# A change to a kernel

A Trainium2 kernel in Tile. Each change is traced through the code before it is run; then its result is given, and at the end why.

## The inputs

From the reference program:

~~~python
kernel_name = 'mk_gnn_ffn_d4_gnn_r32_202eb6'
~~~

The reference program's inputs, by name, type and shape:

~~~text
x: float32 [3125, 256]
src: int32 [50000]
dst: int32 [50000]
L0_gnn_W: float32 [256, 256]
L0_gnn_att_src: float32 [4, 64]
L0_gnn_att_dst: float32 [4, 64]
L0_gnn_bias: float32 [256]
L0_ffn_router_w: float32 [8, 256]
L0_ffn_w1: float32 [8, 256, 256]
L0_ffn_b1: float32 [8, 256]
L0_ffn_w2: float32 [8, 256, 256]
L0_ffn_b2: float32 [8, 256]
L1_gnn_W1: float32 [256, 256]
L1_gnn_a1_src: float32 [4, 64]
L1_gnn_a1_dst: float32 [4, 64]
L1_gnn_W2: float32 [256, 256]
L1_gnn_a2_src: float32 [1, 256]
L1_gnn_a2_dst: float32 [1, 256]
L1_ffn_U_i: float32 [256, 256]
L1_ffn_V_i: float32 [256, 256]
L1_ffn_b_i: float32 [256]
L1_ffn_U_f: float32 [256, 256]
L1_ffn_V_f: float32 [256, 256]
L1_ffn_b_f: float32 [256]
L1_ffn_U_c: float32 [256, 256]
L1_ffn_V_c: float32 [256, 256]
L1_ffn_b_c: float32 [256]
L1_ffn_U_o: float32 [256, 256]
L1_ffn_V_o: float32 [256, 256]
L1_ffn_b_o: float32 [256]
L2_gnn_W1: float32 [256, 256]
L2_gnn_b1: float32 [256]
L2_gnn_W2: float32 [256, 256]
L2_gnn_b2: float32 [256]
L2_gnn_W3: float32 [256, 256]
L2_gnn_b3: float32 [256]
L2_ffn_Wr: float32 [256, 8]
L2_ffn_br: float32 [8]
L2_ffn_ln_g: float32 [8, 256]
L2_ffn_ln_b: float32 [8, 256]
L2_ffn_W1: float32 [8, 256, 1024]
L2_ffn_b1: float32 [8, 1024]
L2_ffn_W2: float32 [8, 1024, 256]
L2_ffn_b2: float32 [8, 256]
L3_gnn_W: float32 [256, 256]
L3_ffn_Wg: float32 [256, 8]
L3_ffn_bg: float32 [8]
L3_ffn_W1: float32 [8, 256, 512]
L3_ffn_b1: float32 [8, 512]
L3_ffn_W2: float32 [8, 512, 256]
L3_ffn_b2: float32 [8, 256]
~~~

## The kernel

This version passes the check below. Parts that the changes do not touch are left out, as marked.

~~~python
from contextlib import ExitStack
import concourse.bass as bass
import concourse.tile as tile
from concourse import mybir
from concourse.ap import dram_disjoint_views
from concourse._compat import with_exitstack
from concourse.masks import make_identity
F32 = mybir.dt.float32
I32 = mybir.dt.int32
BF16 = mybir.dt.bfloat16
FP16 = mybir.dt.float16
AF = mybir.ActivationFunctionType
ALU = mybir.AluOpType
AX = mybir.AxisListType
PSUM = bass.MemoryType.PSUM
DRAM = bass.MemoryType.DRAM
P = 128
N = 3125
NT = 25
NP = NT * P
LAST = N - (NT - 1) * P
D = 256
KD = D // P
NH, HC = 4, 64
E = 8
EP, ET = 125, 400
DUMP = NP * NP
GRP = 5
WIN, HALF = 16, 100
CAP, RUN, PICK = 384, 32, 25
RUNS = EP * ET // RUN + 1
TILES = CAP // P
SLOTS = (2 * N + E * (P - 1)) // P
# ... lines 34 to 46 left out
class Net:
    def __init__(self, ctx, tc, w, out):
# ... lines 49 to 51 left out
        dram = ctx.enter_context(tc.tile_pool(name="dram", bufs=1, space=DRAM))
# ... lines 53 to 60 left out
        self.dis = const.tile([P, NP], F32, name="dis")
# ... lines 62 to 65 left out
        self.slots = dram.tile([E * NP, D + 1], F32, name="slots")
        self.results = dram.tile([2 * NP + SLOTS * P, D], F32, name="results")
        self.after = const.tile([P, P], F32, name="after")
        nc.gpsimd.affine_select(
            out=self.after, in_=self.ones, compare_op=ALU.is_gt, fill=0.0, base=0,
            pattern=[[1, P]], channel_multiplier=-1,
        )
        self.ct = dram.tile([DUMP + P, 1], F32, name="ct")
        self.slot_views = dram_disjoint_views(self.slots, 8)
        self.result_views = dram_disjoint_views(self.results, 4)
        self.ctm = self.ct[0:DUMP, :].rearrange("(t p d) o -> p t (d o)", p=P, d=NP)
# ... lines 77 to 87 left out
    def load_row(self, pool, name, cols):
        t = pool.tile([P, cols], F32, name=name)
        self.nc.sync.dma_start(t, self.w[name].to_broadcast([P, cols]))
        return t
    def load_x(self):
# ... lines 93 to 95 left out
        for t0 in range(0, NT - 1, 6):
            rows = xin[t0 * P : (t0 + 6) * P, :]
            nc.sync.dma_start(self.x[:, t0 : t0 + 6, :], rows.rearrange("(t p) d -> p t d", p=P))
        nc.sync.dma_start(self.x[:LAST, NT - 1, :], xin[full:N, :])
    def store_x(self, t0, n):
        nc = self.nc
        whole = min(n, NT - 1 - t0)
        if whole > 0:
            rows = self.out[t0 * P : (t0 + whole) * P, :]
            nc.sync.dma_start(
                rows.rearrange("(t p) d -> p t d", p=P), self.x[:, t0 : t0 + whole, :]
# ... lines 107 to 123 stand in the diff
        for t in range(NT):
            st = pool.tile([P, 6], F32, name="bnst")
            nc.vector.bn_stats(st, src[:, t, :])
            nc.vector.bn_aggr(mv[:, t, :], st)
        ve = pool.tile([P, NT], F32, name="ve")
        nc.vector.tensor_scalar(ve, mv[:, :, 1], EPS, None, op0=ALU.add)
# ... lines 130 to 132 left out
    def normed(self, dst, src, stats, t):
        mv, rstd = stats
        self.nc.vector.tensor_scalar(
            dst, src[:, t, :], mv[:, t, 0:1], rstd[:, t : t + 1], op0=ALU.subtract, op1=ALU.mult
# ... lines 137 to 146 left out
    def edges_by_window(self, ctx, early):
# ... lines 148 to 154 left out
        picks = c.tile([EP, ET // PICK], I32, name="picks")
# ... lines 156 to 158 left out
        runs = dram.tile([RUNS, 2 * CAP], I32, name="runs")
        nc.sync.dma_start(
            runs, bass.AP(edges.tensor, edges.offset, [[2 * RUN, RUNS], [1, 2 * CAP]])
        )
        def number(name, pattern, rows=P, to=None, channel=0):
            shape = [rows] + [size for step, size in pattern]
            t = c.tile(shape, F32, name=name)
            nc.gpsimd.iota(
                t, pattern=pattern, base=0, channel_multiplier=channel,
                allow_small_or_imprecise_dtypes=True,
            )
            if to is None:
                return t
            short = to.tile(shape, FP16, name=name + "s")
# ... lines 173 to 175 left out
        base = number("base", [[WIN * HALF, 2]], HALF, channel=WIN)
        self.keys = number("keys", [[1, NT * WIN], [0, TILES]], to=keep)
        rows32 = number("rows32", [[1, 2 * WIN], [0, 2 * TILES]], to=c)
# ... lines 179 to 184 left out
        nc.vector.tensor_tensor(
            below, pickf.unsqueeze(1).to_broadcast(three),
            starts[:EP, :].unsqueeze(2).to_broadcast(three), op=ALU.is_lt,
# ... lines 188 to 190 left out
        row = c.tile([HALF, 2], I32, name="row")
        first = c.tile([HALF, 2], F32, name="first")
# ... lines 193 to 198 left out
        nc.vector.tensor_scalar(
            first, ps[:HALF, :2], float(PICK), float(-PICK), op0=ALU.mult, op1=ALU.add
        )
        nc.vector.tensor_scalar(first, first, 0.0, None, op0=ALU.max)
        nc.vector.tensor_copy(row, first)
        nc.vector.tensor_scalar(row, row, RUN.bit_length() - 1, None, op0=ALU.logical_shift_right)
        raw = c.tile([HALF, 2, CAP, 2], I32, name="raw")
        for i in range(2):
            nc.gpsimd.indirect_dma_start(
                out=raw[:, i].rearrange("p e c -> p (e c)"), out_offset=None, in_=runs,
                in_offset=bass.IndirectOffsetOnAxis(ap=row[:, i : i + 1], axis=0),
            )
        sides = [HALF, 2, CAP]
        part = c.tile(sides, I32, name="part")
# ... lines 213 to 220 left out
        for i in range(2):
            nc.vector.tensor_scalar(
                rel[:, i], rel[:, i], base[:, i : i + 1], None, op0=ALU.subtract
# ... lines 224 to 226 left out
        nc.vector.scalar_tensor_tensor(
            inside, rel, float(WIN), inside, op0=ALU.is_lt, op1=ALU.mult
        )
        key = c.tile(sides, F32, name="key")
        nc.vector.scalar_tensor_tensor(key, high, float(WIN), rel, op0=ALU.mult, op1=ALU.add)
        for t in (key, rel):
            nc.vector.scalar_tensor_tensor(t, t, 1.0, inside, op0=ALU.add, op1=ALU.mult)
            nc.vector.tensor_scalar(t, t, -1.0, None, op0=ALU.add)
        turned = []
        for name, of in (("relt", rel), ("lowt", low), ("keyt", key)):
            to = (keep if name != "relt" else c).tile([P, 2 * HALF, TILES], FP16, name=name)
            for i in range(2):
# ... lines 239 to 244 left out
                nc.scalar.copy(
                    to[:, i * HALF : (i + 1) * HALF, :],
                    pt[:, : TILES * HALF].rearrange("p (j w) -> p w j", w=HALF),
                )
            turned.append(to)
# ... lines 250 to 252 left out
        nc.vector.tensor_scalar(out, odd, 0.0, float(WIN), op0=ALU.is_ge, op1=ALU.mult)
# ... lines 254 to 258 left out
        for q0 in range(0, HALF, quarter):
            hot = c.tile(four, BF16, name=f"same{q0 // quarter % 2}")
            nc.vector.tensor_tensor(
                hot, pairs[:, q0 : q0 + quarter].unsqueeze(2).to_broadcast(four),
                rows32.unsqueeze(1).to_broadcast(four), op=ALU.is_equal,
# ... lines 264 to 276 left out
        self.left = keep.tile([1, 1], I32, name="left")
        nc.vector.tensor_scalar(
            self.left, pm[:1, :1], -1.0, float(EP * ET), op0=ALU.mult, op1=ALU.add
        )
        self.roots(c, psum)
    def roots(self, c, psum):
# ... lines 283 to 285 left out
        for t0, n in spans(4):
            pr = psum.tile([P, 512], F32, name="tabp")
            for j in range(n):
                nc.tensor.transpose(
                    pr[:, j * P : (j + 1) * P],
                    root[:, t0 + j : t0 + j + 1].to_broadcast([P, P]), self.ident,
                )
            nc.scalar.copy(self.dis[:, t0 * P : (t0 + n) * P], pr[:, : n * P])
    def table(self):
        nc = self.nc
        with ExitStack() as ctx:
# ... lines 297 to 303 left out
            for w0 in range(0, 2 * HALF, block):
                n = min(block, 2 * HALF - w0)
                cols = out.tile([P, NT, block * WIN], F32, name="cols")
                for w in range(w0, w0 + n):
                    if w % few == 0:
                        four = [P, few, P, TILES]
                        lo = lows.tile(four, BF16, name="lo")
                        nc.vector.tensor_tensor(
                            lo, self.lowt[:, w : w + few, :].unsqueeze(2).to_broadcast(four),
                            self.keys[:, :P, :].unsqueeze(1).to_broadcast(four), op=ALU.is_equal,
                        )
                    if w % two == 0:
                        four = [P, two, keys, TILES]
                        hi = hot.tile(four, BF16, name="hi")
                        nc.vector.tensor_tensor(
                            hi, self.keyt[:, w : w + two, :].unsqueeze(2).to_broadcast(four),
                            self.keys.unsqueeze(1).to_broadcast(four), op=ALU.is_equal,
# ... lines 321 to 334 left out
    def table_again(self):
        again = self.nc.values_load(self.left[0:1, 0:1], min_val=0, max_val=EP * ET)
# ... lines 337 to 339 left out
    def zero_table(self):
        nc = self.nc
        with ExitStack() as ctx:
            z = self.pool(ctx, "zero", 1).tile([P, NP], F32, name="z")
# ... lines 344 to 347 left out
    def build_table(self):
        nc = self.nc
        with ExitStack() as ctx:
# ... lines 351 to 353 left out
            si = c.tile([EP, ET], I32, name="si")
            di = c.tile([EP, ET], I32, name="di")
            nc.sync.dma_start(si, self.w["src"].rearrange("(p t) -> p t", t=ET))
            nc.sync.dma_start(di, self.w["dst"].rearrange("(p t) -> p t", t=ET))
            before = c.tile([P, P], F32, name="before")
            nc.gpsimd.affine_select(
                out=before, in_=self.ones, compare_op=ALU.is_gt, fill=0.0, base=0,
                pattern=[[-1, P]], channel_multiplier=1,
            )
            dump = c.tile([P, 1], F32, name="dump")
            nc.gpsimd.iota(
                dump, pattern=[[0, 1]], base=DUMP, channel_multiplier=1,
                allow_small_or_imprecise_dtypes=True,
# ... lines 367 to 378 left out
            for t0 in range(0, ET, 4):
# ... lines 380 to 393 left out
                if (t0 + 4) % block == 0:
                    b = slice(t0 + 4 - block, t0 + 4)
                    first = wk.tile([EP, block], F32, name="first")
# ... lines 397 to 401 left out
            for t in range(ET):
                nc.gpsimd.indirect_dma_start(
                    out=self.ct,
                    out_offset=bass.IndirectOffsetOnAxis(ap=idx[:, t : t + 1], axis=0),
                    in_=cnt[:, t : t + 1],
                    in_offset=None,
                    compute_op=ALU.add,
                )
    def degrees(self, ctx, c, wk, di):
# ... lines 411 to 413 left out
        iota = c.tile([P, P], F32, name="iota")
        nc.gpsimd.iota(
            iota, pattern=[[1, P]], base=0, channel_multiplier=0,
            allow_small_or_imprecise_dtypes=True,
# ... lines 418 to 429 left out
        for t0 in range(0, ET, eight):
            hot = []
            for part, size in zip(parts, (NT, P)):
                three = [EP, eight, size]
                to = wk.tile(three, BF16, name=f"hot{size}")
# ... lines 435 to 460 left out
    def attention_weights(self, pool, name, att, nh):
# ... lines 462 to 464 left out
        for i, a in enumerate(att):
            row = self.load_row(pool, a, D)
            prod = pool.tile([P, KD, nh, D // nh], F32, name=a + "prod")
            nc.vector.tensor_mul(
                prod.rearrange("p k h c -> p k (h c)"), wt[:, :, :D],
                row.unsqueeze(1).to_broadcast([P, KD, D]),
# ... lines 471 to 480 left out
    def prepare(self, pool, psum, name, nh, hv):
# ... lines 482 to 491 left out
        nc.vector.tensor_scalar(diag, self.ident[:nh, :nh], top, None, op0=ALU.mult)
# ... lines 493 to 495 left out
        m = most.unsqueeze(1).to_broadcast(three)
# ... lines 497 to 507 left out
        for t0, n in spans(5):
            vals = hv[:, t0 : t0 + n, :D].rearrange("p t (h c) -> p t h c", h=nh)
            nc.vector.tensor_mul(
                vals, vals,
                small[:, t0 : t0 + n, :].unsqueeze(3).to_broadcast([P, n, nh, D // nh]),
            )
        return small, source, target
    def sweep(self, ctx, name, nh, psum, source, target, begin, step, finish):
# ... lines 516 to 520 left out
        def target_rows(t0, n):
            q = qpool.tile([P, nh, wide * P], F32, name="q")
            for h in range(nh):
                pq = psum.tile([P, 512], F32, name="tp")
                for j in range(n):
                    nc.tensor.transpose(
                        pq[:, j * P : (j + 1) * P],
                        target[:, t0 + j, h : h + 1].to_broadcast([P, P]), self.ident,
# ... lines 529 to 533 left out
        for i, (t0, n) in enumerate(chunks):
# ... lines 535 to 537 left out
            for s in range(NT):
                v = []
                for h in range(nh):
                    if h % two == 0:
                        pair = vpool.tile([P, two, wide * P], F32, name="v")
                    to = pair[:, h % two, :w]
                    nc.vector.scalar_tensor_tensor(
                        to, q[:, h, :w], source[:, s, h : h + 1], cols[s],
                        op0=ALU.max, op1=ALU.mult,
                    )
                    v.append(to)
# ... lines 549 to 559 left out
    def missed(self, pool, psum, name, den, need):
# ... lines 561 to 563 left out
        nc.vector.tensor_scalar(low, den, TINY, None, op0=ALU.is_gt)
        nc.vector.tensor_scalar(low, low, -1.0, 1.0, op0=ALU.mult, op1=ALU.add)
        nc.vector.tensor_mul(low, low, need.unsqueeze(2).to_broadcast([P, NT, nh]))
        count = pool.tile([P, 1], F32, name=name + "count")
        nc.vector.tensor_reduce(count, low, AX.XY, ALU.add)
        pc = psum.tile([P, 512], F32, name="tp")
        nc.tensor.matmul(pc[:1, :1], count, self.ones[:, 0:1], start=True, stop=True)
        return pc[:1, :1]
    def attend4(self, ctx, name, psum, hv, loops, need, done, ready=None):
# ... lines 573 to 586 left out
        def step(acc, s, v):
            first, last, w = s == 0, s == NT - 1, v[0].shape[-1]
            for h in range(nh):
                r = h % 2 * HC
                nc.tensor.matmul(
                    acc[h // 2][r : r + HC, :w], hv[:, s, h * HC : (h + 1) * HC], v[h],
                    start=first, stop=last, tile_position=(0, r),
                )
            for h in range(nh):
                r = h * 32
                nc.tensor.matmul(
                    acc[2][r : r + 32, :w], small[:, s, h : h + 1].to_broadcast([P, 32]), v[h],
                    start=first, stop=last, tile_position=(0, r),
                )
        def finish(t0, n, acc):
# ... lines 602 to 616 left out
            def rows(j):
# ... lines 618 to 633 left out
            pieces = [sums]
            for j in range(n):
                more = []
                pieces.append(lambda j=j, more=more: more.extend(rows(j) or []))
                pieces += [lambda i=i, more=more: more[i]() if i < len(more) else None
                           for i in range(2)] if not loops else []
            if ready:
                pieces += ready(psum, t0, n)
            return pieces
# ... lines 643 to 671 left out
    def gnn0(self, experts):
        nc, x = self.nc, self.x
        with ExitStack() as ctx:
# ... lines 675 to 678 left out
            bad = c.tile([1, 1], I32, name="g0bad")
            with ExitStack() as inner:
                early = inner.enter_context(ExitStack())
                self.edges_by_window(inner, early)
                self.load_x()
                pc = self.pool(early, "g0proj", 1)
                pw = self.pool(early, "g0projwork", 3)
                psum = self.pool(early, "g0projps", 4, space=PSUM)
# ... lines 687 to 693 stand in the diff
                    self.normed(xn, x, stats, t)
                    xt = pw.tile([P, KD, P], F32, name="xt")
                    self.transposed(psum, xt, xn)
                    nc.vector.scalar_tensor_tensor(
                        x[:, t, :], x[:, t, :], -1.0, xn, op0=ALU.add, op1=ALU.add
                    )
# ... lines 700 to 704 left out
            def done(t, num, inv):
                rows = wk.tile([P, NH, HC], F32, name="rows")
                for h in range(NH):
                    nc.scalar.mul(rows[:, h, :], num[:, h, :], inv[:, h : h + 1])
                r = rows.rearrange("p h c -> p (h c)")
# ... lines 710 to 731 left out
    def gnn1(self):
# ... lines 733 to 735 left out
        with ExitStack() as ctx:
            c = self.pool(ctx, "g1const", 1)
            need = c.tile([P, NT], F32, name="need")
            nc.vector.tensor_scalar(need, self.deg, 1.0, None, op0=ALU.is_gt)
            bad = c.tile([1, 2], F32, name="g1bad")
            badi = c.tile([1, 1], I32, name="g1badi")
# ... lines 742 to 745 left out
            with ExitStack() as first:
                c1 = self.pool(first, "g1const1", 1)
                wk = self.pool(first, "g1work", 2)
                hv1 = c1.tile([P, NT, D + 2 * NH], F32, name="g1ahv")
                with ExitStack() as inner:
                    pc = self.pool(inner, "g1proj", 1)
                    pw = self.pool(inner, "g1projwork", 3)
                    psum = self.pool(inner, "g1projps", 4, space=PSUM)
                    wt = self.attention_weights(
                        pc, "L1_gnn_W1", [f"L1_gnn_a1_{side}" for side in ("src", "dst")], NH
                    )
                    stats = self.norm_stats(pc, x)
# ... lines 758 to 763 left out
                psum = self.pool(first, "g1aps", 2, space=PSUM)
                def between(t, num, inv):
                    rows = wk.tile([P, NH, HC], F32, name="rows")
                    for h in range(NH):
                        nc.scalar.activation(
                            rows[:, h, :], num[:, h, :], AF.Relu, scale=inv[:, h : h + 1]
                        )
                    xt = wk.tile([P, KD, P], F32, name="ht")
                    return [
                        lambda: self.transposed(psum, xt, rows.rearrange("p h c -> p (h c)")),
                        lambda: self.values(psum, xt, wt2, hv2, t),
                    ]
                missed = self.attend4(first, "g1a", psum, hv1, False, need, between)
                nc.vector.tensor_copy(bad[:, 0:1], missed)
            def done(t, num, inv):
                nc.vector.scalar_tensor_tensor(
                    x[:, t, :], num, inv, x[:, t, :], op0=ALU.mult, op1=ALU.add
# ... lines 781 to 790 left out
    def project(self, pool, psum, xt, t, wt, att, nh, hv, scores):
# ... lines 792 to 797 left out
        for a, to in ((att[0], a_src), (att[1], a_dst)):
            prod = pool.tile([P, NH, HC], F32, name="prod")
            nc.vector.tensor_mul(prod, vals, a.rearrange("p (h c) -> p h c", c=HC))
            if nh == NH:
                nc.vector.tensor_reduce(to[:, t, :], prod, AX.X, ALU.add)
            else:
                nc.vector.tensor_reduce(to[:, t, :], prod, AX.XY, ALU.add)
        nc.vector.tensor_scalar(a_src02[:, t, :], a_src[:, t, :], -0.2, None, op0=ALU.mult)
    def attend(self, ctx, name, nh, loops, hv, scores, done):
# ... lines 807 to 815 left out
        for t0, n in spans(wide):
# ... lines 817 to 819 left out
            for s in range(NT):
                off = two.tile([P, cw], F32, name="off")
                nc.vector.tensor_scalar(
                    off[:, :w], cols[s], 0.0, NEG, op0=ALU.is_equal, op1=ALU.mult
# ... lines 824 to 841 left out
            nc.vector.scalar_tensor_tensor(tv, tv, 0.2, tv, op0=ALU.mult, op1=ALU.max)
            u = one.tile([P, 2, wide, nh], F32, name="u")
            nc.vector.tensor_sub(u[:, 0, :n, :], ad, tv)
            nc.vector.scalar_tensor_tensor(
                u[:, 1, :n, :], ad, 0.2, tv, op0=ALU.mult, op1=ALU.subtract
            )
            ub = one.tile([P, 2, nh, cw], F32, name="ub")
            for side in range(2):
                for h in range(nh):
                    pt = psum.tile([P, 512], F32, name="tp")
                    for j in range(n):
                        nc.tensor.transpose(
                            pt[:, j * P : (j + 1) * P],
                            u[:, side, j, h : h + 1].to_broadcast([P, P]),
# ... lines 856 to 859 left out
            for s in range(NT):
# ... lines 861 to 872 left out
                nc.vector.scalar_tensor_tensor(vw, rw, -1.0, vw, op0=ALU.mult, op1=ALU.max)
                nc.scalar.activation(vw, vw, AF.Exp)
                nc.vector.tensor_mul(vw, vw, cols[s].unsqueeze(1).to_broadcast([P, nh, w]))
# ... lines 876 to 883 left out
            for j in range(n):
# ... lines 885 to 893 left out
                rows = two.tile([P, NH, HC], F32, name="rows")
                nc.vector.tensor_mul(
                    rows, pt[:, :, 0:HC], den.unsqueeze(2).to_broadcast([P, NH, HC])
                )
                done(t0 + j, rows)
# ... lines 899 to 903 left out
    def gnn0_general(self):
        nc, x = self.nc, self.x
        with ExitStack() as ctx:
# ... lines 907 to 910 left out
            with ExitStack() as inner:
                pc = self.pool(inner, "gen_g0proj", 1)
                pw = self.pool(inner, "gen_g0projwork", 3)
                psum = self.pool(inner, "gen_g0projps", 4, space=PSUM)
                wt = self.load_matrix(pc, "L0_gnn_W", D)
                att = [self.load_row(pc, f"L0_gnn_att_{side}", D) for side in ("src", "dst")]
                stats = self.norm_stats(pc, x)
# ... lines 918 to 924 left out
            def done(t, rows):
                r = rows.rearrange("p h c -> p (h c)")
# ... lines 927 to 934 left out
    def gnn1_general(self):
        nc, x = self.nc, self.x
        with ExitStack() as ctx:
# ... lines 938 to 942 left out
            with ExitStack() as first:
                c1 = self.pool(first, "gen_g1const1", 1)
                hv1, scores1 = self.layer_tiles(c1, "gen_g1a", NH)
                with ExitStack() as inner:
                    pc = self.pool(inner, "gen_g1proj", 1)
# ... lines 948 to 959 left out
                def between(t, rows):
                    r = rows.rearrange("p h c -> p (h c)")
# ... lines 962 to 965 left out
                self.attend(first, "gen_g1a", NH, False, hv1, scores1, between)
            def done(t, rows):
                nc.vector.tensor_add(
                    x[:, t, :], x[:, t, :], rows.rearrange("p h c -> p (h c)")
# ... lines 970 to 1007 left out
    def gcn(self, name, weights, biases, loops, experts):
        nc, x = self.nc, self.x
        with ExitStack() as ctx:
# ... lines 1011 to 1023 left out
            else:
                some = c.tile([P, NT], F32, name="some")
                nc.vector.tensor_scalar(some, self.deg, -1.0, 0.0, op0=ALU.add, op1=ALU.is_gt)
# ... lines 1027 to 1057 left out
            def add(t, acc):
                nc.vector.scalar_tensor_tensor(
                    x[:, t, :], acc, disc[:, t : t + 1], x[:, t, :], op0=ALU.mult, op1=ALU.add
# ... lines 1061 to 1065 left out
    def recurrence(self):
        nc, x = self.nc, self.x
        Q, R, NG = 4, 32, 3
        J = D // Q
        W = NG * J
        G, L = GROUPS, CHUNK
        T = G * R * L
        with ExitStack() as ctx:
# ... lines 1074 to 1077 left out
            for q in range(Q):
                row = self.w["lstm_b"][:, q].rearrange("o g j -> o (g j)")
                nc.sync.dma_start(bs[q * R : (q + 1) * R, :], row.to_broadcast([R, W]))
            pre = c.tile([P, G, L, W], F32, name="pre")
            hist = c.tile([P, G, L, KD, R], F32, name="hist")
            ends = c.tile([P, 2, G, J], F32, name="ends")
            moved = c.tile([P, 2, G, J], F32, name="moved")
            start_t = c.tile([P, 2, KD, R], F32, name="startt")
            bad = c.tile([1, 1], I32, name="bad")
# ... lines 1087 to 1094 left out
            with ExitStack() as inner:
                wk = self.pool(inner, "lprojwork", 3)
                xt = self.pool(inner, "lprojx", 1).tile([P, KD, NP], F32, name="xt")
# ... lines 1098 to 1111 left out
            with ExitStack() as inner:
# ... lines 1113 to 1115 left out
                nc.vector.memset(ends, 0.0)
                nc.vector.memset(start_t, 0.0)
                nc.vector.memset(hist[:, :, L - 1], 0.0)
                rows = [self.ident[:, q * R : (q + 1) * R] for q in range(Q)]
                def before_h(g, s):
                    pz = psum.tile([P, W], F32, name="pz", padded_shape=[P, 512])
                    quarters(pz, rows, pre[:, g, s, :], True, False)
                    return pz
                def round_():
                    first = wk.tile([P, 2, J], F32, name="first")
                    celt = wk.tile([P, KD, R], F32, name="celt")
                    nc.vector.tensor_copy(start_t[:, 0, :, 1:], hist[:, 1, L - 1, :, 0 : R - 1])
                    nc.vector.transpose(celt.rearrange("p k r -> p (k r)"), ends[:, 1, 1, :])
                    nc.vector.tensor_copy(start_t[:, 1, :, 1:], celt[:, :, 0 : R - 1])
                    for i in range(2):
                        nc.vector.transpose(
                            first[:, i, :], start_t[:, i].rearrange("p k r -> p (k r)")
                        )
                    h = [first[:, 0, :], ends[:, 0, 0, :]]
                    cell = [first[:, 1, :], ends[:, 1, 0, :]]
# ... lines 1136 to 1160 left out
                    for g in range(G):
                        for i, now in enumerate((h[g], cell[g])):
                            nc.vector.tensor_sub(moved[:, i, g, :], now, ends[:, i, g, :])
                            nc.vector.tensor_copy(ends[:, i, g, :], now)
# ... lines 1165 to 1168 left out
                nc.vector.tensor_scalar(last, last, -1.0, 1.0, op0=ALU.mult, op1=ALU.add)
                nc.vector.tensor_mul(moved, moved, moved)
                nc.vector.tensor_scalar(moved, moved, TOL * TOL, None, op0=ALU.is_le)
                nc.vector.tensor_scalar(moved, moved, -1.0, 1.0, op0=ALU.mult, op1=ALU.add)
                nc.vector.tensor_scalar(
                    moved[:, :, 1, :], moved[:, :, 1, :], last, None, op0=ALU.mult
# ... lines 1175 to 1177 left out
                pc = pst.tile([P, 512], F32, name="pc")
                nc.tensor.matmul(pc[:1, :1], count, self.ones[:, 0:1], start=True, stop=True)
                nc.vector.tensor_copy(bad, pc[:1, :1])
# ... lines 1181 to 1187 left out
            with ExitStack() as inner:
                hall = self.pool(inner, "lall", 1).tile([P, KD, NP], F32, name="hall")
# ... lines 1190 to 1196 left out
                for t in range(NT):
                    po = psum.tile([P, 512], F32, name="po")
                    for k in range(KD):
                        nc.tensor.transpose(
                            po[:, k * P : (k + 1) * P], hall[:, k, t * P : (t + 1) * P], self.ident
                        )
                    xs = x[:, t, :].rearrange("p (q k r) -> p k q r", k=KD, r=R)
                    nc.vector.tensor_add(
                        xs, xs, po[:, :D].rearrange("p (k q r) -> p k q r", k=KD, r=R)
                    )
class Experts:
    def __init__(self, net, ctx, name, hid, router, w1, b1, w2, b2, bias=None, gain=None,
                 shift=None, keep_tokens=False, weighted=True, store=False):
        self.net, self.nc, self.tc, self.name, self.hid = net, net.nc, net.tc, name, hid
        self.names = (w1, w2)
        self.own, self.keep, self.weighted, self.store = gain is not None, keep_tokens, weighted, store
        nc = self.nc
        self.ctx = ctx
        c = self.c = net.pool(ctx, name + "const", 1)
        self.router = net.load_matrix(c, router, E)
        self.bias = net.load_row(c, bias, E) if bias else None
        self.b2 = net.load(c, b2, [E, D])
        self.params = net.w[name + "_params"]
        three = [P, NT, E]
        self.logits = c.tile(three, F32, name="logits")
        self.sel = c.tile(three, F32, name="sel")
        self.pos = c.tile(three, F32, name="pos")
        self.slotf = c.tile([P, NT, 2], F32, name="slotf")
        self.sloti = c.tile([P, NT, 2], I32, name="sloti")
        self.first = c.tile([P, E], F32, name="first")
        self.upto = c.tile([P, E], F32, name="upto")
        nc.gpsimd.iota(
# ... lines 1229 to 1234 stand in the diff
            allow_small_or_imprecise_dtypes=True,
        )
        self.earlier = c.tile([P, E, E], F32, name="earlier")
        nc.vector.memset(self.earlier, 0.0)
        for e in range(1, E):
            nc.vector.memset(self.earlier[:, e, 0:e], 1.0)
    def begin(self, ctx):
        self.wk = self.net.pool(ctx, self.name + "front", 2)
        self.big = self.net.pool(ctx, self.name + "frontrows", 1)
        self.nc.vector.tensor_copy(self.upto, self.first)
    def normalized(self, src, dsts):
# ... lines 1246 to 1254 left out
        for j, x in enumerate(src):
            nc.vector.tensor_scalar(
                dsts[j], x, mv[:, j, 0:1], rstd[:, j : j + 1], op0=ALU.subtract, op1=ALU.mult
            )
    def front(self, psum, t0, n):
        nc, net, wk, x = self.nc, self.net, self.wk, self.net.x
# ... lines 1261 to 1263 left out
        def norm():
            rows = got["rows"] = self.big.tile([P, 4, 2, D + 1], F32, name="rows")
            to = [rows[:, j, 0, :D] for j in range(n)]
            if self.own:
                plain = got["plain"] = self.big.tile([P, 4, D], F32, name="plain")
                self.normalized(src, [plain[:, j, :] for j in range(n)])
                self.normalized([plain[:, j, :] for j in range(n)], to)
                got["tokens"] = [plain[:, j, :] for j in range(n)]
            else:
                self.normalized(src, to)
                got["tokens"] = to
            got["xnt"] = self.big.tile([P, 4, KD, P], F32, name="xnt")
        def turn(j):
            net.transposed(psum, got["xnt"][:, j], got["tokens"][j])
            nc.scalar.copy(got["rows"][:, j, 1, :D], got["rows"][:, j, 0, :D])
            if self.keep:
                nc.vector.tensor_add(src[j], src[j], got["tokens"][j])
        def route():
# ... lines 1282 to 1287 left out
            if self.bias is not None:
                nc.vector.tensor_add(logits, scores, self.bias.unsqueeze(1).to_broadcast(three))
            else:
                nc.vector.tensor_copy(logits, scores)
            other = logits.unsqueeze(2).to_broadcast(four)
            mine = logits.unsqueeze(3).to_broadcast(four)
# ... lines 1294 to 1296 left out
            nc.vector.tensor_mul(tied, tied, self.earlier.unsqueeze(1).to_broadcast(four))
            nc.vector.tensor_tensor(ahead, other, mine, op=ALU.is_gt)
            nc.vector.tensor_add(ahead, ahead, tied)
            nc.vector.tensor_reduce(sel, ahead, AX.X, ALU.add)
            nc.vector.tensor_scalar(sel, sel, 2.0, None, op0=ALU.is_lt)
            if t0 + n == NT:
                nc.vector.tensor_mul(sel, sel, net.real[:, ts].unsqueeze(2).to_broadcast(three))
        def place():
# ... lines 1305 to 1310 left out
            for j in range(n):
                nc.vector.tensor_add(pos[:, j, :], pr[:, j * E : (j + 1) * E], self.upto)
                nc.vector.tensor_add(
                    self.upto, self.upto, pr[:, w + j * E : w + (j + 1) * E]
                )
            far = float(2**17)
            slots = self.slotf[:, ts, :]
            q = wk.tile([P, 4, E], F32, name="q")[:, :n]
            nc.vector.scalar_tensor_tensor(q, pos, -far, sel, op0=ALU.add, op1=ALU.mult)
            nc.vector.tensor_reduce(slots[:, :, 0], q, AX.X, ALU.min)
            nc.vector.tensor_scalar(slots[:, :, 0], slots[:, :, 0], far, None, op0=ALU.add)
            q = wk.tile([P, 4, E], F32, name="q")[:, :n]
            nc.vector.tensor_mul(q, pos, sel)
            nc.vector.tensor_reduce(slots[:, :, 1], q, AX.X, ALU.max)
            nc.vector.tensor_copy(self.sloti[:, ts, :], slots)
            nc.vector.tensor_copy(got["rows"][:, :n, :, D], self.rows_to[:, ts, :])
        def send(j):
            t = t0 + j
            m = P if t < NT - 1 else LAST
            for r in range(2):
                nc.gpsimd.indirect_dma_start(
                    out=net.slot_views[(2 * t + r) % len(net.slot_views)],
                    out_offset=bass.IndirectOffsetOnAxis(ap=self.sloti[:m, t, r : r + 1], axis=0),
                    in_=got["rows"][:m, j, r, :], in_offset=None,
# ... lines 1335 to 1340 stand in the diff
        nc.vector.tensor_sub(count, self.upto, self.first)
        whole = pool.tile([P, E], I32, name="whole")
        nc.vector.tensor_scalar(whole, count, float(P - 1), None, op0=ALU.add)
        nc.vector.tensor_scalar(whole, whole, 7, None, op0=ALU.logical_shift_right)
        tiles = pool.tile([P, E], F32, name="tiles")
        nc.vector.tensor_copy(tiles, whole)
# ... lines 1347 to 1352 left out
        nc.gpsimd.iota(
            number, pattern=[[1, SLOTS]], base=0, channel_multiplier=0,
            allow_small_or_imprecise_dtypes=True,
        )
        experts = pool.tile([P, E], F32, name="experts")
        nc.gpsimd.iota(
# ... lines 1359 to 1369 stand in the diff
            last.unsqueeze(1).to_broadcast(three), op=ALU.is_ge,
        )
        expert = pool.tile([P, SLOTS], F32, name="expert")
        nc.vector.tensor_reduce(expert, past, AX.X, ALU.add)
        nc.vector.tensor_mul(past, past, tiles.unsqueeze(1).to_broadcast(three))
        start = pool.tile([P, SLOTS], F32, name="start")
        nc.vector.tensor_reduce(start, past, AX.X, ALU.add)
        nc.vector.tensor_tensor(
            past, expert.unsqueeze(2).to_broadcast(three),
            experts.unsqueeze(1).to_broadcast(three), op=ALU.is_equal,
        )
        nc.vector.tensor_mul(past, past, count.unsqueeze(1).to_broadcast(three))
        left = pool.tile([P, SLOTS], F32, name="left")
        nc.vector.tensor_reduce(left, past, AX.X, ALU.add)
        nc.vector.tensor_sub(start, number, start)
        nc.vector.scalar_tensor_tensor(
# ... lines 1386 to 1398 stand in the diff
            regs[:, :, 1], expert[0:1, :], float(2 * self.hid), None, op0=ALU.mult
        )
        nc.vector.tensor_scalar(start, start, float(P), None, op0=ALU.mult)
        nc.vector.scalar_tensor_tensor(
            start, expert, float(NP), start, op0=ALU.mult, op1=ALU.add
        )
        nc.vector.tensor_scalar(
            regs[:, :, 2], start[0:1, :], float(E * NP - P), None, op0=ALU.min
        )
        self.regs = regs
    def weights(self, pool):
# ... lines 1410 to 1412 left out
        if self.weighted:
# ... lines 1414 to 1416 left out
            nc.vector.tensor_sub(pr, self.logits, col.unsqueeze(2).to_broadcast(three))
# ... lines 1418 to 1422 left out
            nc.vector.tensor_mul(comb, comb, col.unsqueeze(2).to_broadcast(three))
        share = self.c.tile([P, NT, 2], F32, name="share")
        for r in range(2):
            mine = pool.tile(three, F32, name="mine")
            nc.vector.tensor_tensor(
                mine, self.pos, self.slotf[:, :, r : r + 1].to_broadcast(three), op=ALU.is_equal
# ... lines 1429 to 1432 left out
    def run(self):
        nc, net, tc, x = self.nc, self.net, self.tc, self.net.x
# ... lines 1435 to 1438 left out
        with ExitStack() as ctx:
            wp = net.pool(ctx, self.name + "weights", 1)
            sm = net.pool(ctx, self.name + "small", 1)
            w1 = wp.tile([P, E * KD * hid], F32, name="w1")
            w2 = wp.tile([P, E * nhc * D], F32, name="w2")
            for e in range(E):
                cut = slice(e * 2 * hid, (e + 1) * 2 * hid)
                nc.sync.dma_start(
                    w1[:, cut].rearrange("p (k o) -> p k o", k=KD),
                    net.w[self.names[0]][e].rearrange("(k p) o -> p k o", p=P),
                )
                nc.sync.dma_start(
# ... lines 1451 to 1456 stand in the diff
            xp = net.pool(inner, self.name + "x", 4)
            wk = net.pool(inner, self.name + "work", 2)
            psum = net.pool(inner, self.name + "ps", 2, space=PSUM)
            psh = net.pool(inner, self.name + "psh", 3, space=PSUM)
            pst = net.pool(inner, self.name + "pst", 2, space=PSUM)
            psy = net.pool(inner, self.name + "psy", 1, space=PSUM)
            state = {}
            def load(i):
# ... lines 1465 to 1468 left out
                at = nc.values_load(
                    self.regs[0:1, i, 2:3], SP_ONLY, min_val=0, max_val=E * NP - P,
                    skip_runtime_bounds_check_because="clamped on the chip",
                )
                rows = xp.tile([P, D + 1], F32, name="slots")
                nc.sync.dma_start(rows, net.slots[bass.ds(at, P), :])
                par = xp.tile([P, pcols], F32, name="par")
                nc.sync.dma_start(
                    par, self.params[bass.ds(e, 1), :, :].rearrange("e p c -> (e p) c")
                )
                state[i] = {"rows": rows, "par": par}
            def turn(i):
# ... lines 1481 to 1483 left out
                for k in range(KD):
                    nc.tensor.transpose(
                        pt[:, k * P : (k + 1) * P], st["rows"][:, k * P : (k + 1) * P], net.ident
# ... lines 1487 to 1496 left out
                to = st["to"] = wk.tile([P, 1], I32, name="to")
                mine = self.result_rows[:, i : i + 1]
                nc.vector.copy_predicated(mine, self.valid[:, i : i + 1], st["rows"][:, D : D + 1])
                nc.vector.tensor_copy(to, mine)
            def expand(i):
# ... lines 1502 to 1506 left out
                st["w1"] = w1[:, bass.ds(off, 2 * hid)]
                st["w2"] = w2[:, bass.ds(off, 2 * hid)]
# ... lines 1509 to 1531 left out
            def shrink(i):
                st = state.pop(i)
                py = psy.tile([P, 512], F32, name="py")
# ... lines 1535 to 1541 left out
                nc.gpsimd.indirect_dma_start(
                    out=net.result_views[i % len(net.result_views)],
                    out_offset=bass.IndirectOffsetOnAxis(ap=st["to"], axis=0),
                    in_=y, in_offset=None,
# ... lines 1546 to 1561 left out
            rp = net.pool(ctx, self.name + "results", 2)
            for t0, n in spans(3):
                got = rp.tile([P, 3, 2, D], F32, name="got")
                full = min(n, NT - 1 - t0)
                if full:
                    nc.sync.dma_start(
                        got[:, :full],
                        net.results[2 * t0 * P : 2 * (t0 + full) * P, :].rearrange(
# ... lines 1570 to 1572 left out
                if t0 + n == NT:
                    nc.sync.dma_start(
                        got[:LAST, n - 1],
                        net.results[2 * (NT - 1) * P : 2 * N, :].rearrange(
# ... lines 1577 to 1579 left out
                for j in range(n):
                    t = t0 + j
                    m = P if t < NT - 1 else LAST
                    for r in range(2):
                        nc.vector.scalar_tensor_tensor(
                            x[:m, t, :], got[:m, j, r, :], share[:m, t, r : r + 1], x[:m, t, :],
                            op0=ALU.mult, op1=ALU.add,
                        )
                if self.store:
                    net.store_x(t0, n)
@with_exitstack
def gnn_ffn_kernel(ctx: ExitStack, tc: tile.TileContext, w, out: bass.AP):
    net = Net(ctx, tc, w, out)
    with ExitStack() as part:
        f0 = Experts(
            net, part, "f0", 256, "L0_ffn_router_w", "L0_ffn_w1", "L0_ffn_b1", "L0_ffn_w2",
            "L0_ffn_b2", keep_tokens=True,
        )
        net.gnn0(f0)
        f0.run()
    net.gnn1()
    net.recurrence()
    with ExitStack() as part:
        f2 = Experts(
            net, part, "f2", 1024, "L2_ffn_Wr", "L2_ffn_W1", "L2_ffn_b1", "L2_ffn_W2", "L2_ffn_b2",
            bias="L2_ffn_br", gain="L2_ffn_ln_g", shift="L2_ffn_ln_b",
# ... lines 1606 to 1610 left out
    with ExitStack() as part:
        f3 = Experts(
            net, part, "f3", 512, "L3_ffn_Wg", "L3_ffn_W1", "L3_ffn_b1", "L3_ffn_W2", "L3_ffn_b2",
            bias="L3_ffn_bg", weighted=False, store=True,
# ... lines 1615 to 1617 left out
def laid_out(inputs):
# ... lines 1619 to 1638 left out
    ):
        a[name + "_params"] = np.concatenate([a[k] for k in parts], axis=2).transpose(1, 0, 2)
    gates = "ioc"
    quarters = (4, 64)
    for part, to in (("U", "lstm_u"), ("V", "lstm_v"), ("b", "lstm_b")):
        gate = [a[f"L1_ffn_{part}_{g}"].reshape(-1, *quarters) for g in gates]
        a[to] = np.stack(gate, axis=2)
    edges = np.stack([a["src"], a["dst"]], axis=1)
# ... lines 1647 to 1650 left out
def kernel(**inputs):
# ... lines 1652 to 1665 left out
    return r.results[0]["out"]
~~~

## The check

Each version is built for the chip and then run in the instruction-level simulator with its race detector on. The run must end, and the outputs must be finite and agree with the reference within bounds. A version can fail by a data race, a semaphore race, a deadlock, NaN or inf, wrong values, a read of memory that it has not written, or a refusal by the build. The simulator fills memory that was never written with NaN and refuses most reads of bytes that still belong to an earlier tile. Tile gives a tile its slot at its first write; tiles of one tag take their slots in the order in which the code first writes them, while other ready work may be reordered; a deadlock over slots is found when the kernel is built. The race detector takes semaphore waits and drains, with what follows from them, as order. Queue order serves between TensorE's matmuls and transposes, except in the row-tile case below; on another engine it does not order a compute instruction's write after an earlier compute instruction's read, whatever the distance. It also counts as data races, when nothing orders them, two engines on one PSUM bank and 32-partition quadrant, reads included; two matmuls from different row tiles of one tiling mode into one bank and quadrant; and two Pool instructions in which different Q7 cores both read or both write the same 16 partitions, the cores being counted from each operand's start partition. A wait on an engine's compute instruction covers its earlier compute instructions. Most reads of SBUF or PSUM bytes last written under another tensor's name are refused, padding included.

## Change 1, to the kernel above

~~~diff
--- before.py
+++ after.py
@@ -107,17 +107,11 @@
             )
         if t0 + n == NT:
             nc.sync.dma_start(self.out[(NT - 1) * P : N, :], self.x[:LAST, NT - 1, :])
-    def clear_slots(self, pool):
-        nc = self.nc
+    def open_slots(self, pool):
         z = pool.tile([P, D + 1], F32, name="z")
-        nc.vector.memset(z, 0.0)
-        nc.sync.dma_start(self.results[2 * NP : 2 * NP + P, :], z[:, :D])
-        many, pieces = E * NP // P, 8
-        rows = self.slots.rearrange("(p s r) d -> p s r d", p=P, s=pieces)
-        for s in range(pieces):
-            nc.sync.dma_start(
-                rows[:, s], z.unsqueeze(1).to_broadcast([P, many // pieces, D + 1])
-            )
+        self.nc.vector.memset(z, 0.0)
+        self.nc.sync.dma_start(self.slots[0:P, :], z)
+        self.nc.sync.dma_start(self.results[2 * NP : 2 * NP + P, :], z[:, :D])
     def norm_stats(self, pool, src):
         nc = self.nc
         mv = pool.tile([P, NT, 2], F32, name="mv")
@@ -687,7 +681,7 @@
                 wt = self.attention_weights(
                     pc, "L0_gnn_W", [f"L0_gnn_att_{side}" for side in ("src", "dst")], NH
                 )
-                self.clear_slots(pc)
+                self.open_slots(pc)
                 stats = self.norm_stats(pc, x)
                 for t in range(NT):
                     xn = pw.tile([P, D], F32, name="xn")
@@ -1229,6 +1223,11 @@
             self.first, pattern=[[NP, E]], base=0, channel_multiplier=0,
             allow_small_or_imprecise_dtypes=True,
         )
+        self.place = c.tile([P, 1], F32, name="place")
+        nc.gpsimd.iota(
+            self.place, pattern=[[0, 1]], base=0, channel_multiplier=1,
+            allow_small_or_imprecise_dtypes=True,
+        )
         self.rows_to = c.tile([P, NT, 2], F32, name="rowsto")
         nc.gpsimd.iota(
             self.rows_to, pattern=[[2 * P, NT], [1, 2]], base=0, channel_multiplier=2,
@@ -1335,6 +1334,22 @@
                 )
         pieces = [norm] + [lambda j=j: turn(j) for j in range(n)] + [route, place]
         return pieces + [lambda j=j: send(j) for j in range(n)]
+    def clear_ends(self, pool):
+        nc, net = self.nc, self.net
+        z = pool.tile([P, D + 1], F32, name="z")
+        nc.vector.memset(z, 0.0)
+        end = pool.tile([P, E], F32, name="end")
+        to = pool.tile([P, E], I32, name="ends")
+        nc.vector.tensor_scalar(end, self.first, float(NP - 1), None, op0=ALU.add)
+        nc.vector.scalar_tensor_tensor(
+            to, self.upto, self.place, end, op0=ALU.add, op1=ALU.min
+        )
+        for e in range(E):
+            nc.gpsimd.indirect_dma_start(
+                out=net.slot_views[e % len(net.slot_views)],
+                out_offset=bass.IndirectOffsetOnAxis(ap=to[:, e : e + 1], axis=0),
+                in_=z, in_offset=None,
+            )
     def schedule(self, pool):
         nc = self.nc
         count = pool.tile([P, E], F32, name="count")
@@ -1359,11 +1374,6 @@
             experts, pattern=[[1, E]], base=0, channel_multiplier=0,
             allow_small_or_imprecise_dtypes=True,
         )
-        place = pool.tile([P, 1], F32, name="place")
-        nc.gpsimd.iota(
-            place, pattern=[[0, 1]], base=0, channel_multiplier=1,
-            allow_small_or_imprecise_dtypes=True,
-        )
         past = pool.tile(three, F32, name="past")
         nc.vector.tensor_tensor(
             past, number.unsqueeze(2).to_broadcast(three),
@@ -1386,13 +1396,16 @@
             left, start, float(-P), left, op0=ALU.mult, op1=ALU.add
         )
         self.valid = self.c.tile([P, SLOTS], I32, name="valid")
-        nc.vector.tensor_scalar(self.valid, left, place, None, op0=ALU.is_gt)
+        nc.vector.tensor_scalar(self.valid, left, self.place, None, op0=ALU.is_gt)
         self.result_rows = self.c.tile([P, SLOTS], F32, name="resultrows")
         nc.gpsimd.iota(
             self.result_rows, pattern=[[P, SLOTS]], base=2 * NP, channel_multiplier=1,
             allow_small_or_imprecise_dtypes=True,
         )
         regs = self.c.tile([1, SLOTS, 4], I32, name="regs")
+        nc.vector.scalar_tensor_tensor(
+            start, expert, float(E), start, op0=ALU.is_lt, op1=ALU.mult
+        )
         nc.vector.tensor_scalar(expert, expert, float(E - 1), None, op0=ALU.min)
         nc.vector.tensor_copy(regs[:, :, 0], expert[0:1, :])
         nc.vector.tensor_scalar(
@@ -1451,6 +1464,7 @@
                     w2[:, cut].rearrange("p (k o) -> p k o", k=nhc),
                     net.w[self.names[1]][e].rearrange("(k p) o -> p k o", p=P),
                 )
+            self.clear_ends(sm)
             self.schedule(sm)
             share, comb = self.weights(sm)
             inner = ctx.enter_context(ExitStack())
~~~

### Trace

1. Inventory of the diff.
 - `clear_slots` becomes `open_slots`. It writes zeros to `slots[0:P]` and `results[2*NP:2*NP+P]` only.
 - The call in `gnn0` is renamed. Pool `pc` keeps tag `z`, [128, 257] F32.
 - `self.place`, [P, 1] F32, is a new iota in the `c` pool of each Experts.
 - `clear_ends` is new. It uses tags `z`, `end` and `ends` in the given pool, and eight indirect DMAs into `slot_views[e % 8]`.
 - The local `place` in `schedule` is removed, and `self.valid` uses `self.place`.
 - A `scalar_tensor_tensor` on `start`, [P, 56], comes before the clamp of `expert`.
 - `run` calls `self.clear_ends(sm)` before `self.schedule(sm)`.

2. Names. Does `self.place` shadow a method? `def place()` is a local function inside `front`, and `pieces` uses the bare local name. No method of that name is printed in the class. `open_slots` uses `self.nc` throughout and leaves no bare `nc`. `clear_ends` sets both `nc` and `net`.

3. Who now writes the rows that `load` reads? Before, all 8*3200 = 25600 rows were zeroed. Now the writers are `open_slots` (rows 0..127), `send` and `clear_ends`. `begin` sets `upto = first = e*3200`, and `place()` adds the totals, while `count = upto - first` recovers the count. So after the front `upto[e] = 3200e + count[e]`, the first free row. `self.after` is built with `is_gt`, which fits an exclusive prefix; lines 1305 to 1310, which form `pr`, are left out, but `count` rests on the same sum.

4. Indices. `end = 3200e + 3199`, and `to = min(upto + place, end)` with place = p from `channel_multiplier=1`. With e=0 and count 780, rows 780..907 are cleared. With e=3 and count 0, rows 9600..9727. With e=7 and count 3125, 22400+3125+p reaches 25652 and is clamped to 25599, inside the tensor. All values are below 2^24, so fp32 is exact and the I32 conversion is of whole numbers.

5. Do the rows read by used tiles lie within the written ones? A used tile k of expert e reads `3200e+128k` to `+127`, with k < ceil(count/128). The last row is at most 3200e + count + 126, and the clear reaches count + 127. For count 780 there are 7 tiles, rows 0..895; sends cover 0..779 and the clear 780..907. For count 3125 there are 25 tiles, rows to 3199, and the clear covers 3125..3199 through the clamp. For count 768 there are 6 tiles ending at 767, all sent. Every byte is written, column D included, since `z` has D+1 columns.

6. Unused tiles. SLOTS = (6250+1016)//128 = 56, and a typical routing fills about 53. Tile 55 then has expert = 8. The former address was (55-53)*128 + 7*3200, on rows possibly unwritten now. The new line multiplies `start` by `expert < 8`, giving 0, before `expert` is clamped to 7. Then 0*128 + 7*3200 = 22400. Rows 22400..22527 are written whatever count[7] is: with 0, wholly by the clear; with 50, by 50 sends and then the clear; with 800, by sends. The order of the two lines decides this, and it is right.

7. Does zeroing `start` spoil `valid`? `left = start*(-128) + left` and `self.valid` both come before the new line. For an unused tile no expert equals 8, so left is 0 - 128*k, and `left > place` is 0 everywhere. `copy_predicated` keeps `result_rows`, the dump rows 2*NP + 128i + p. Expert 7's finite data goes there, and the combine reads only rows below 2*N. For used tiles the factor is 1. The in-place form names `start` as input and output with the same pattern, so each element is read before its own write.

8. Operands. `scalar_tensor_tensor(to, self.upto, self.place, end, ...)` has two SBUF tensors and a [P, 1] scalar, all starting at partition 0, in one quadrant. The eight scatters use `to[:, e:e+1]`, the same shape of offset as `sloti[:m, t, r:r+1]`. No PSUM operand appears on Pool.

9. Repeated indices. If count[e] > 3072, several lanes hit row 3200e+3199. The Trainium skill says a repeated row in a plain scatter keeps one writer's data. All writers carry zeros, so the value is the same. It needs one expert to take nearly every token.

10. Order between the clear and the sends. Views are treated as disjoint from one another, so the clear in view e may run beside a send of another view. Sends of this Experts write rows below `upto`, the clear writes rows from `upto` up, and the clamp at 3199 is above any count (at most 3125). Clears of different experts stay in separate 3200-row blocks. There is no shared byte.

11. Order against `open_slots`. Expert 0's sends overwrite rows 0..127, so the base write must come first. It is made under `self.slots`, the parent of the views, and each view as the target of an indirect DMA spans the whole tensor. The same parent-to-view relation keeps loads after sends through `net.slots[bass.ds(at, P), :]`. The body of `dram_disjoint_views` is not printed.

12. Between Experts. An f0 clear in view b and an f2 send in view a can touch the same row. f0's loads read the parent and so wait for all views' writes; f2's sends write after those loads. Each f2 view receives sends ahead of its clear (50 sends over 8 views). The chain clear, load, send closes this across views.

13. Is `self.upto` complete when the clear reads it? It is a tracked tile, as `count` in `schedule` already relies on. `z` is written by memset and then read by Pool DMAs, with the dependency on the tile. Tags `z`, `end`, `ends` in a bufs=1 pool are never read after `clear_ends`. Even a hidden use of one of these tags in `schedule` would wait only for the eight DMAs, which depend on nothing later.

14. Space. `sm` grows by 1028 B for `z` plus two 32 B tiles, and `place` moves to `c`. For f2, w1 and w2 take 65536 B each; x is 25600 and `dis` 12800, together 169472 of about 212992. The remaining pools are partly left out, so no total can be formed, and growth is about 1.1 KiB.

15. The removed block carried eight DMA writes and their implied waits before the first sends; the one remaining base write still orders rows 0..127, and no other row now has an earlier writer in f0. The riskiest access is the load of an unused tile; `start, expert, float(E), start, op0=ALU.is_lt` closes it, with `clear_ends` for partial tiles. Remaining doubts are the unseen space total and view semantics. The forecast is a pass.

Verdict before the run: it passes the check (chance of passing: 85 in 100).

### Result

The version passed the check. It also gave the right result on a Trainium2 chip.

## Why change 1 passed

A near version produced NaN or inf:

~~~text
NonfiniteError: slots_76 has 15934 nan elements, 48.4375%
~~~

From that version to this one:

~~~diff
--- before.py
+++ after.py
@@ -1201,11 +1201,9 @@
 class Experts:
     def __init__(self, net, ctx, name, hid, router, w1, b1, w2, b2, bias=None, gain=None,
-                 shift=None, keep_tokens=False, weighted=True, store=False,
-                 clear=False):
+                 shift=None, keep_tokens=False, weighted=True, store=False):
         self.net, self.nc, self.tc, self.name, self.hid = net, net.nc, net.tc, name, hid
         self.names = (w1, w2)
         self.own, self.keep, self.weighted, self.store = gain is not None, keep_tokens, weighted, store
         nc = self.nc
-        self.clear = clear
         self.ctx = ctx
         c = self.c = net.pool(ctx, name + "const", 1)
@@ -1467,6 +1465,5 @@
                     net.w[self.names[1]][e].rearrange("(k p) o -> p k o", p=P),
                 )
-            if self.clear:
-                self.clear_ends(sm)
+            self.clear_ends(sm)
             self.schedule(sm)
             share, comb = self.weights(sm)
@@ -1611,5 +1608,5 @@
         f0 = Experts(
             net, part, "f0", 256, "L0_ffn_router_w", "L0_ffn_w1", "L0_ffn_b1", "L0_ffn_w2",
-            "L0_ffn_b2", keep_tokens=True, clear=True,
+            "L0_ffn_b2", keep_tokens=True,
         )
         net.gnn0(f0)
~~~

The change removes the zeroing of all 25600 rows of `slots`, while `load` still reads whole 128-row tiles. For an expert with `count` tokens, the tiles end at most at row 3200e + count + 126. `send` writes up to the last token. `clear_ends` then writes from `self.upto` through count + 127, clamped to the block by `op1=ALU.min`. Every used tile is therefore fully written, in each of the three Experts, because `self.clear_ends(sm)` stands unconditionally in `run`.

Tiles beyond the used ones are sent to row 22400 by `start, expert, float(E), start, op0=ALU.is_lt`, placed before `expert` is clamped. Those 128 rows are always written by sends or by the clear.

The near version called `clear_ends` only where `clear=True`, which was f0. Its message gives 15934 NaN elements, which is 62 rows of 257, or 62 of 128. That fits a partial tile with 66 written rows and a tail that nobody wrote. The tile is likely one of f2's: in that version f0 has its clear, and f2 does not. There an expert received more tokens than in f0, so f0's clear did not reach its tail. The rule comes from the code and the check: unwritten memory is NaN, and a load reads all P rows.

The trace in hindsight. The forecast was right. Step 5 decided it, by comparing the last row read, count + 126, with the last row cleared, count + 127; step 6 closed the unused tiles. Step 6's "about 53" filled tiles is a guess, without effect on its argument. Steps 11 and 12 rested on the unprinted body of `dram_disjoint_views`, and step 14 on pools left out. The pass settles that the kernel fits and that the race detector found these accesses ordered on the test's inputs. The case of step 9, more than 3072 tokens on one expert, was not shown to be run.

To carry over. When a full clear of a scatter buffer is replaced by clearing tails, compare the last row any tile load reads with the last row written, for every user of the buffer, and check where unused tiles point.
